# A change to a kernel

A Trainium2 kernel in raw Bass. Each change is traced through the code before it is run; then its result is given, and at the end why.

## The inputs

The reference program's inputs, by name, type and shape:

~~~text
x: float32 [6250, 256]
src: int32 [200000]
dst: int32 [200000]
edge_attr_64: float32 [200000, 64]
edge_weight: float32 [200000]
L0_gnn_weight: float32 [256, 256]
L0_gnn_attn_l: float32 [4, 64]
L0_gnn_attn_r: float32 [4, 64]
L1_gnn_ln_g: float32 [256]
L1_gnn_ln_b: float32 [256]
L1_gnn_Wq: float32 [256, 256]
L1_gnn_bq: float32 [256]
L1_gnn_Wk: float32 [256, 256]
L1_gnn_bk: float32 [256]
L1_gnn_Wv: float32 [256, 256]
L1_gnn_bv: float32 [256]
L1_gnn_Wo: float32 [256, 256]
L1_gnn_bo: float32 [256]
L1_gnn_Wdk: float32 [256, 64]
L1_gnn_bdk: float32 [256]
L1_gnn_Wdv: float32 [256, 64]
L1_gnn_bdv: float32 [256]
~~~

## The kernel

This version passes the check below. Parts that the changes do not touch are left out, as marked.

~~~python
import math
from contextlib import ExitStack
import concourse.bass as bass
from concourse import mybir
P = 128
F32 = mybir.dt.float32
F32R = mybir.dt.float32r
BF16 = mybir.dt.bfloat16
I32 = mybir.dt.int32
U32 = mybir.dt.uint32
ALU = mybir.AluOpType
ACT = mybir.ActivationFunctionType
# ... lines 13 to 16 left out
H = 256
HEADS = 4
DH = H // HEADS
R = 64
LOT = 10
GROUP = 4
BLOCK_TILES = 8
BLOCK = P * BLOCK_TILES
class Turns:
    def __init__(self, eng, name):
        self.eng = eng
        self.now, self.next, self.now16, self.next16 = (
            eng.alloc_register(f"{name}_{x}") for x in ("now", "next", "now16", "next16"))
        self.before, self.after, self.before16 = (eng.alloc_register(f"{name}_{x}") for x in ("before", "after", "before16"))
        for reg, start in ((self.before, 0), (self.now, 1), (self.next, 2), (self.after, 3), (self.before16, 0), (self.now16, 16), (self.next16, 32)):
            eng.reg_mov(reg, start)
        self.tiles, self.tiles_before = (eng.alloc_register(f"{name}_{x}") for x in ("tiles", "tiles_before"))
        self.reached = eng.alloc_register(f"{name}_reached")
        eng.reg_mov(self.tiles, LOT)
        eng.reg_mov(self.tiles_before, 0)
    def tile(self, j):
        return self.eng.snap(self.tiles, min_val=LOT) + (j + 1)
    def tile_before(self, j):
        return self.eng.snap(self.tiles_before, min_val=0) + (j + 1)
    def reach(self, j):
        self.eng.reg_add(self.reached, self.tiles, j + 1)
        return self.reached
    def reach_before(self, j):
        self.eng.reg_add(self.reached, self.tiles_before, j + 1)
        return self.reached
    def step(self):
        self.eng.reg_add(self.tiles, self.tiles, LOT)
        self.eng.reg_add(self.tiles_before, self.tiles_before, LOT)
        for reg, by in ((self.before, 1), (self.now, 1), (self.next, 1), (self.after, 1), (self.before16, 16), (self.now16, 16), (self.next16, 16)):
            self.eng.reg_add(reg, reg, by)
def gnn_kernel(nc, x, src_tiles, dst_tiles, edge_weight_tiles, src_first, dst_first, edge_attr_t,
               weight, attn_l, attn_r, ln_g, ln_b, wqkv_t, bqkv, wo_t, bo, wd_t, bd, out):
    N = x.shape[0]
    E = edge_attr_t.shape[1]
    BLOCKS = -(-E // BLOCK)
    TILES = -(-N // (P * LOT)) * LOT
    NP = TILES * P
    assert NP >= N + P, "a window that starts at the last node stays in the tables"
    LOTS = TILES // LOT
    FULL, REST = N // P, N % P
    TAB = H + 2 * HEADS
# ... lines 63 to 69 stand in the diff
        def keep(name, shape, dt):
            return top.enter_context(nc.sbuf_tensor(name, shape, dt))
        x_sb = keep("x_sb", [P, TILES, H], F32)
        ident = keep("ident", [P, P], F32)
        ident_bf = keep("ident_bf", [P, P], BF16)
        iota = keep("iota", [P, P], F32)
        steps = keep("steps", [P, 64], F32)
        wqkv = keep("wqkv", [P, 2, 3 * H], F32)
        bias_qkv = keep("bias_qkv", [P, 3 * H], F32)
        wo = keep("wo", [P, 2, H], F32)
        bo_rep = keep("bo_rep", [P, H], F32)
        src_idx = keep("src_idx", [P, BLOCKS * BLOCK_TILES], I32)
# ... lines 82 to 88 left out
        with nc.cleanup_on_exit(), ExitStack() as ctx:
            def sb(name, shape, dt):
                return ctx.enter_context(nc.sbuf_tensor(name, shape, dt))
            def psum(name, shape, dt):
                return ctx.enter_context(nc.psum_tensor(name, shape, dt))
            def sem(name):
                return nc.alloc_semaphore(name=name)
# ... lines 96 to 132 left out
            go = sem("go")
            angle_ready, sine_ready, bd_zero = sem("angle_ready"), sem("sine_ready"), sem("bd_zero")
            landed, stored = ([sem(f"{n}{j}") for j in range(LOT)] for n in ("landed", "stored"))
            turned, turned_copied, projected, projected_copied, out_free = (
                sem(n) for n in ("turned", "turned_copied", "projected", "projected_copied", "out_free"))
            with nc.Block() as block:
                @block.sync
                def _(sp):
# ... lines 141 to 149 left out
                    with sp.Fori(0, LOTS) as lot:
                        for j in range(LOT):
                            reached = turn.reach(j)
# ... lines 153 to 165 left out
                def _(pool):
# ... lines 167 to 181 left out
                    def load(row, j, rows):
                        reached = turn.reach_before(j)
# ... lines 184 to 237 left out
                def _(pe):
# ... lines 239 to 242 left out
                    def turn_tile(j, lands):
# ... lines 244 to 246 left out
                        for k in range(2):
                            last = nc.tensor.transpose(turned_ps[:, j % 2, k * P:(k + 1) * P], x_in[:, j, k * P:(k + 1) * P], ident[:])
                        last.then_inc(turned, 1)
                    def lot_products(lands):
                        turn_tile(0, lands[0])
                        for j in range(LOT):
# ... lines 253 to 256 left out
                            for k in range(2):
                                last = nc.tensor.matmul(xt_ps[:, j % 2, 0:TAB], x_t[:, j % 2, k * P:(k + 1) * P], w_ext[:, k, :], start=(k == 0), stop=(k == 1))
# ... lines 259 to 266 left out
                    for part, (a, b) in enumerate(((0, 512), (512, 768))):
                        for k in range(2):
                            last = nc.tensor.matmul(bias_ps[part][:, 0:b - a], b_wide[:, k, :], wqkv[:, k, a:b], start=(k == 0), stop=(k == 1))
                        last.then_inc(bias_done, 1)
                @block.vector
                def _(dve):
# ... lines 273 to 281 left out
                    for a in range(2):
                        for k in range(2):
                            last = nc.vector.tensor_tensor(w_attn[:, a, k, :], w_ext[:, k, 0:H], attn[:, a, :], ALU.mult)
                    then(last)
                    for a in range(2):
                        for k in range(2):
                            last = nc.vector.tensor_reduce(w_ext[:, k, H + a * HEADS:H + (a + 1) * HEADS],
# ... lines 289 to 350 left out
class Scope:
    def __init__(self, nc, ctx, prefix):
        self.nc, self.ctx, self.prefix = nc, ctx, prefix
    def sb(self, name, shape, dt):
        return self.ctx.enter_context(self.nc.sbuf_tensor(self.prefix + name, shape, dt))
    def psum(self, name, shape, dt):
        return self.ctx.enter_context(self.nc.psum_tensor(self.prefix + name, shape, dt))
    def sem(self, name):
        return self.nc.alloc_semaphore(name=self.prefix + name)
    def sems(self, name, n):
        return [self.sem(f"{name}{j}") for j in range(n)]
def layer0(nc, a):
    x_sb, ident, wqkv, bias_qkv, first_idx = (a[n] for n in ("x_sb", "ident", "wqkv", "bias_qkv", "first_idx"))
    xt_tab, q_tab, kv_tab, TILES, LOTS, TAB = (a[n] for n in ("xt_tab", "q_tab", "kv_tab", "TILES", "LOTS", "TAB"))
    with nc.cleanup_on_exit(), ExitStack() as ctx:
        scope = Scope(nc, ctx, "l0_")
        sb, psum, sem, sems = scope.sb, scope.psum, scope.sem, scope.sems
        idx = sb("idx", [P, 2, LOT], I32)
# ... lines 369 to 379 left out
        inverse = sb("inverse", [P, LOT], F32)
        rstd = sb("rstd", [P, LOT], F32)
        shift = sb("shift", [P, LOT], F32)
# ... lines 383 to 389 stand in the diff
        kv_ps = psum("kv_ps", [P, 2, 2 * H], F32)
        src_landed, dst_landed = sems("src_landed", LOT), sems("dst_landed", LOT)
        idx_ready, scored, leaked, topped, centred, exped, totalled, inverted, alpha_ready = (
            sem(n) for n in ("idx_ready", "scored", "leaked", "topped", "centred", "exped", "totalled", "inverted", "alpha_ready"))
        weighed_ready, mixed_ready, sum_ready, stat_ready, x1_ready, stat2_ready, normed_ready = (
            sem(n) for n in ("weighed", "mixed", "sum", "stat", "x1", "stat2", "normed_ready"))
# ... lines 396 to 403 stand in the diff
            @block.gpsimd
            def _(pool):
                turn = Turns(pool, "pool_l0")
                pool.sem_inc(go, 1)
                for s in [idx_ready]:
                    pool.sem_inc(s, 1)
                with pool.Fori(0, LOTS) as lot:
                    pool.wait_ge(scored, turn.now)
                    pool.wait_ge(weighed_ready, turn.tile_before(LOT - 1))
                    nc.gpsimd.tensor_copy(idx[:], first_idx[:, :, bass.ds(lot * LOT, LOT)]).then_inc(idx_ready, 1)
                    pool.wait_ge(go, 1)
                    pool.wait_ge(idx_ready, turn.next)
                    for j in range(LOT):
                        pool.indirect_dma_start(by_src[:, j, :], None, xt_tab,
                                                bass.IndirectOffsetOnAxis(ap=idx[:, 0, j:j + 1], axis=0)).then_inc(src_landed[j], 16)
                        reached = turn.reach_before(j)
                        pool.wait_ge(go, 1)
                        pool.wait_ge(weighed_ready, reached)
                        pool.indirect_dma_start(by_dst[:, j, :], None, xt_tab,
                                                bass.IndirectOffsetOnAxis(ap=idx[:, 1, j:j + 1], axis=0)).then_inc(dst_landed[j], 16)
                    turn.step()
            @block.sync
            def _(sp):
                turn = Turns(sp, "sp_l0")
                sp.sem_inc(out_free, 2 * LOT)
                def release(j):
                    sp.wait_ge(stored[j], turn.now16)
                    sp.wait_ge(stored2[j], turn.now16)
                    sp.sem_inc(out_free, 1)
                with sp.Fori(0, LOTS) as lot:
# ... lines 434 to 440 stand in the diff
                        sp.wait_ge(kv_copied, reached)
                        sp.dma_start(kv_tab[bass.ds(lot * (LOT * P) + j * P, P), :], kv_out[:, j, :]).then_inc(stored2[j], 16)
                        if j >= 4:
                            release(j - 4)
# ... lines 445 to 448 left out
            def _(pe):
                turn = Turns(pe, "pe_l0")
                pe.sem_inc(turned, LOT)
                pe.sem_inc(q_done, LOT)
                pe.sem_inc(kv_done, 2 * LOT)
                with pe.Fori(0, LOTS) as lot:
                    def turn_tile(j):
                        pe.wait_ge(normed_ready, turn.tile(j))
                        wait_slot(pe, turned_copied, j, turn)
                        for k in range(2):
                            last = nc.tensor.transpose(turned_ps[:, j % 2, k * P:(k + 1) * P], normed[:, j, k * P:(k + 1) * P], ident[:])
                        last.then_inc(turned, 1)
                    turn_tile(0)
                    for j in range(LOT):
                        if j + 1 < LOT:
                            turn_tile(j + 1)
                        pe.wait_ge(turned_copied, turn.tile(j))
                        wait_slot(pe, q_copied, j, turn)
                        for k in range(2):
                            last = nc.tensor.matmul(q_ps[:, j % 2, 0:H], normed_t[:, j % 2, k * P:(k + 1) * P], wqkv[:, k, 0:H],
                                                    start=(k == 0), stop=(k == 1))
                        last.then_inc(q_done, 1)
                        wait_slot(pe, kv_copied, j, turn)
                        for k in range(2):
                            last = nc.tensor.matmul(kv_ps[:, j % 2, :], normed_t[:, j % 2, k * P:(k + 1) * P], wqkv[:, k, H:3 * H],
                                                    start=(k == 0), stop=(k == 1))
                        last.then_inc(kv_done, 1)
                    turn.step()
            @block.scalar
            def _(act):
# ... lines 479 to 485 stand in the diff
                    if j >= 2:
                        act.wait_ge(kv_done, turn.tile(j - 2))
# ... lines 488 to 493 stand in the diff
                    nc.scalar.activation(prob[:], score[:], ACT.Exp).then_inc(exped, 1)
                def root(inverses, scales):
                    act.wait_ge(inverses, turn.next)
                    nc.scalar.activation(rstd[:], inverse[:], ACT.Sqrt).then_inc(scales, 1)
                def first_norm(lot):
                    root(inverse_ready, rstd_ready)
                    act.wait_ge(shift_ready, turn.next)
                    for j in range(LOT):
                        nc.scalar.activation(x_sb[:, bass.ds(lot * LOT + j, 1), :].rearrange("p a c -> p (a c)"), summed[:, j, :], ACT.Identity,
                                             bias=shift[:, j:j + 1], scale=rstd[:, j:j + 1]).then_inc(x1_ready, 1)
                def second_norm(lot):
                    root(inverse2_ready, rstd2_ready)
                    act.wait_ge(shift2_ready, turn.next)
                    for j in range(LOT):
                        reached = turn.reach_before(j)
                        act.wait_ge(go, 1)
                        act.wait_ge(turned, reached)
                        nc.scalar.activation(normed[:, j, :],
                                             x_sb[:, bass.ds(lot * LOT + j, 1), :].rearrange("p a c -> p (a c)"), ACT.Identity,
                                             bias=shift[:, j:j + 1], scale=rstd[:, j:j + 1]).then_inc(normed_ready, 1)
                probabilities()
                first_norm(0)
                second_norm(0)
# ... lines 517 to 545 stand in the diff
                        dve.wait_ge(dst_landed[j], turn.now16)
                    nc.vector.tensor_tensor(score[:], by_src[:, :, H:H + HEADS], by_dst[:, :, H + HEADS:], ALU.add).then_inc(scored, 1)
                    dve.wait_ge(scored, turn.next)
                    nc.vector.scalar_tensor_tensor(out=leaky[:], in0=score[:], scalar=SLOPE, in1=score[:], op0=ALU.mult, op1=ALU.max).then_inc(leaked, 1)
# ... lines 550 to 552 left out
                    nc.vector.tensor_tensor(score[:], leaky[:], top_score[:].unsqueeze(2).broadcast_to([P, LOT, HEADS]), ALU.subtract).then_inc(centred, 1)
                    dve.wait_ge(exped, turn.next)
                    nc.vector.tensor_reduce(total[:], prob[:], AX.X, ALU.add).then_inc(totalled, 1)
# ... lines 556 to 558 left out
                    nc.vector.tensor_tensor(leaky[:], prob[:], top_score[:].unsqueeze(2).broadcast_to([P, LOT, HEADS]), ALU.mult).then_inc(alpha_ready, 1)
                    dve.wait_ge(alpha_ready, turn.next)
                def scale_and_shift(aggregated, added_eps, inverses, scales, shifts):
                    dve.wait_ge(aggregated, turn.next)
                    nc.vector.tensor_scalar(shift[:], mean_var[:, :, 1], EPS, None, ALU.add).then_inc(added_eps, 1)
# ... lines 564 to 566 left out
                    nc.vector.scalar_tensor_tensor(out=shift[:], in0=mean_var[:, :, 0], scalar=-1.0, in1=rstd[:], op0=ALU.mult, op1=ALU.mult).then_inc(shifts, 1)
                def mix(lot, lagged):
                    for i in range(LOT + 4):
                        if i < LOT:
                            nc.vector.tensor_tensor(weighed[:, i % 3, :].rearrange("p (h d) -> p h d", h=HEADS),
                                                    by_dst[:, i, 0:H].rearrange("p (h d) -> p h d", h=HEADS),
                                                    leaky[:, i, :].unsqueeze(2).broadcast_to([P, HEADS, DH]), ALU.mult).then_inc(weighed_ready, 1)
                        if 0 <= i - 1 < LOT:
                            j = i - 1
                            dve.wait_ge(weighed_ready, turn.tile(j))
                            nc.vector.tensor_reduce(mixed[:, j % 3, :], weighed[:, j % 3, :].rearrange("p (h d) -> p d h", h=HEADS), AX.X, ALU.add).then_inc(mixed_ready, 1)
                        if 0 <= i - 2 < LOT:
                            j = i - 2
                            dve.wait_ge(mixed_ready, turn.tile(j))
                            dve.wait_ge(x1_ready, turn.tile_before(j))
                            nc.vector.tensor_tensor(summed[:, j, :].rearrange("p (h d) -> p h d", h=HEADS),
                                                    x_sb[:, bass.ds(lot * LOT + j, 1), :].rearrange("p a (h d) -> p (a h) d", h=HEADS),
                                                    mixed[:, j % 3, :].unsqueeze(1).broadcast_to([P, HEADS, DH]), ALU.add).then_inc(sum_ready, 1)
                        if 0 <= i - 3 < LOT:
                            j = i - 3
                            dve.wait_ge(sum_ready, turn.tile(j))
                            nc.vector.bn_stats(stats[:, j, :], summed[:, j, :]).then_inc(stat_ready, 1)
                        if 0 <= i - 4 < LOT:
                            j = i - 4
                            reached = turn.reach(j)
                            dve.wait_ge(go, 1)
                            dve.wait_ge(stat_ready, reached)
# ... lines 594 to 599 stand in the diff
                    dve.wait_ge(normed_ready, turn.tile_before(LOT - 1))
                    mix(lot, lagged)
# ... lines 602 to 607 stand in the diff
                            dve.wait_ge(go, 1)
                            dve.wait_ge(x1_ready, reached)
                            nc.vector.bn_stats(stats[:, i, :], x_sb[:, bass.ds(lot * LOT + i, 1), :].rearrange("p a c -> p (a c)")).then_inc(stat2_ready, 1)
                        if i >= 1:
                            reached = turn.reach(i - 1)
                            dve.wait_ge(go, 1)
                            dve.wait_ge(stat2_ready, reached)
# ... lines 615 to 631 stand in the diff
    q_tab, kv_tab, sum_tab, edge_attr_t, NP, N, E, BLOCKS = (
        a[n] for n in ("q_tab", "kv_tab", "sum_tab", "edge_attr_t", "NP", "N", "E", "BLOCKS"))
    T, G = BLOCK_TILES, GROUP
    HALF = BLOCK // 2
    with nc.cleanup_on_exit(), ExitStack() as ctx:
        scope = Scope(nc, ctx, "e_")
        sb, psum, sem, sems = scope.sb, scope.psum, scope.sem, scope.sems
        attr = sb("attr", [P, 2, HALF], F32)
        high = sb("high", [P, 2, HALF], F32R)
        low = sb("low", [P, 2, HALF], F32R)
# ... lines 642 to 657 stand in the diff
        attn = sb("attn", [P, 2, G], F32)
        sums = sb("sums", [P, H], F32)
        gate_ps = [psum(f"gate_ps{s}", [P, 2 * H], F32) for s in range(2)]
        q_ps = psum("q_ps", [P, T, H], F32)
        hot_ps = psum("hot_ps", [P, G, P], BF16)
        sum_ps = psum("sum_ps", [P, H], F32)
        attr_top, attr_bottom = sems("attr_top", 2), sems("attr_bottom", 2)
        q_landed = sem("q_landed")
# ... lines 666 to 677 stand in the diff
        sums_2 = sem("sums_2")
        go = sem("go")
        zeroed, dummy_gathers, ready = sem("zeroed"), sem("dummy_gathers"), sem("ready")
        def visits(eng, t):
            return eng.value_load(walk[0:1, 0, bass.ds(t, 1)], min_val=1, max_val=-(-N // P))
        def window_row(eng, first, r):
            return nc.s_assert_within(first + r * P, 0, NP - P,
                                      skip_runtime_bounds_check_because="a window starts at or below the largest dst")
# ... lines 686 to 689 left out
        with nc.Block() as block:
            @block.sync
            def _(sp):
                turn = Turns(sp, "sp_e")
                def load_attr(g, first):
                    sp.wait_ge(go, 1)
                    sp.wait_ge(high_ready[g], turn.now)
                    sp.wait_ge(low_ready[g], turn.now)
                    part = edge_attr_t[:, bass.ds(first + g * HALF, HALF)]
# ... lines 699 to 701 left out
                with sp.Fori(0, BLOCKS) as t:
                    n = visits(sp, t)
                    node = sp.value_load(walk[0:1, 1, bass.ds(t, 1)], min_val=0, max_val=N - 1)
                    edge = sp.value_load(walk[0:1, 2, bass.ds(t, 1)], min_val=0, max_val=E - BLOCK)
# ... lines 706 to 713 stand in the diff
                load_attr(0, 0)
            @block.gpsimd
# ... lines 716 to 732 stand in the diff
                nc.gpsimd.memset(low[:].bitcast(F32), 0.0).then_inc(dummy_gathers, 1)
                pool.wait_ge(dummy_gathers, 2)
                nc.gpsimd.memset(low[64:65, :, :].bitcast(F32), 1.0).then_inc(dummy_gathers, 1)
# ... lines 736 to 765 stand in the diff
                for group in (gate_done, q_done, hot_turned):
                    for s in group:
                        pe.sem_inc(s, 1)
                for s in summed_2:
# ... lines 770 to 779 stand in the diff
                    for k in range(g * G, g * G + G):
                        last = nc.tensor.transpose(hot_ps[:, k % G, :], hot[:, k, :], ident_bf[:])
                    last.then_inc(hot_turned[g], 1)
                def gate(k):
                    g = k // G
                    if k % G == 0:
                        pe.wait_ge(high_ready[g], turn.next)
                        pe.wait_ge(low_ready[g], turn.next)
                    if k >= 2:
                        pe.wait_ge(gate_ready[k - 2], turn.next)
                    else:
                        pe.wait_ge(gate_ready[T - 2 + k], turn.now)
                    cols = slice((k % G) * P, (k % G + 1) * P)
                    nc.tensor.matmul(gate_ps[k % 2][:], high[:, g, cols], wd_hi_lo[:], start=True, stop=False)
# ... lines 794 to 808 stand in the diff
                    with pe.Fori(0, n):
                        for g in range(2):
                            for j in range(G):
# ... lines 812 to 817 left out
                        turn.step()
                for k in range(T):
                    segment_sum(k)
# ... lines 821 to 827 stand in the diff
                    act.wait_ge(attr_top[g], landed)
                    act.wait_ge(attr_bottom[g], landed)
                    act.wait_ge(gate_done[G * g + G - 1], used)
                    nc.scalar.copy(tiled(high[:, g, :]), columns(attr[:, g, :])).then_inc(high_ready[g], 1)
                def weigh(k):
                    act.wait_ge(attn_2[k // G], turn.next)
                    act.wait_ge(summed_2[k], turn.now)
# ... lines 835 to 848 stand in the diff
                    act.wait_ge(summed_2[T - 1], turn.next)
# ... lines 850 to 862 stand in the diff
                                weigh(2 * k + 1)
                            tile(k)
                            if k == 1:
                                round_attr(1, turn.now16, turn.now)
# ... lines 867 to 869 left out
                        for k in range(G, T):
# ... lines 871 to 873 left out
                            tile(k)
                            if k == G + 1:
# ... lines 876 to 882 stand in the diff
                        turn.step()
                for k in range(G):
                    weigh(k)
                second_silu()
                for k in range(G, T):
                    weigh(k)
                take_sums()
# ... lines 890 to 930 stand in the diff
                    nc.vector.tensor_tensor(tiled(low[0:R, g, :]), columns(attr[0:R, g, :]), tiled(high[0:R, g, :]), ALU.subtract).then_inc(low_ready[g], 1)
                used_before = [turn.now]
                dve.wait_ge(zeroed, 1)
                low_attr(0, turn.next)
                with dve.Fori(0, BLOCKS) as t:
                    n = visits(dve, t)
                    with dve.Fori(0, n) as r:
                        nc.vector.tensor_scalar(place[:], dst_f[:, bass.ds(t * T, T)], window_f[:, bass.ds(t, 1)],
                                                steps[:, bass.ds(r, 1)], ALU.subtract, ALU.subtract).then_inc(place_ready, 1)
                        for j in range(G):
                            edges(G + j)
                            if j == 0:
                                attend(0)
# ... lines 944 to 952 stand in the diff
                        for j in range(G):
                            edges(j)
                            if j == 0:
                                attend(1)
                                dve.wait_ge(attn_2[0], turn.next)
                                dve.wait_ge(attn_2[1], turn.next)
                                nc.vector.tensor_copy(cut_now[:].rearrange("p g j -> p (g j)"), cut[:, bass.ds(t * T, T)])
# ... lines 960 to 970 left out
def output_stage(nc, a):
    x_sb, ident, wo, bo_rep, sum_tab, out, TILES, LOTS, N = (
        a[n] for n in ("x_sb", "ident", "wo", "bo_rep", "sum_tab", "out", "TILES", "LOTS", "N"))
    with nc.cleanup_on_exit(), ExitStack() as ctx:
        scope = Scope(nc, ctx, "o_")
        sb, psum, sem, sems = scope.sb, scope.psum, scope.sem, scope.sems
        sums = sb("sums", [P, LOT, H], F32)
# ... lines 978 to 988 left out
        landed, stored, go = sems("landed", LOT), sems("stored", LOT), sem("go")
        turned, turned_copied, done, biased, sum_ready, stat_ready, result_ready, result_free = (
            sem(n) for n in ("turned", "turned_copied", "done", "biased", "sum_ready", "stat_ready", "result_ready", "result_free"))
        var_ready, padded, inverse_ready, rstd_ready, shift_ready = (
            sem(n) for n in ("var_ready", "padded", "inverse_ready", "rstd_ready", "shift_ready"))
        with nc.Block() as block:
            @block.sync
            def _(sp):
                turn = Turns(sp, "sp_o")
                with sp.Fori(0, LOTS) as lot:
                    for j in range(LOT):
                        reached = turn.reach_before(j)
# ... lines 1001 to 1005 left out
            def _(pool):
# ... lines 1007 to 1009 left out
                def store(row, j, rows):
                    reached = turn.reach(j)
# ... lines 1012 to 1034 left out
            def _(pe):
# ... lines 1036 to 1038 left out
                def turn_tile(j):
                    pe.wait_ge(landed[j], turn.now16)
                    wait_slot(pe, turned_copied, j, turn)
                    for k in range(2):
                        last = nc.tensor.transpose(turned_ps[:, j % 2, k * P:(k + 1) * P], sums[:, j, k * P:(k + 1) * P], ident[:])
                    last.then_inc(turned, 1)
                with pe.Fori(0, LOTS):
                    turn_tile(0)
                    for j in range(LOT):
# ... lines 1048 to 1051 left out
                        for k in range(2):
                            last = nc.tensor.matmul(out_ps[:, j % 2, 0:H], sums_t[:, j % 2, k * P:(k + 1) * P], wo[:, k, :],
# ... lines 1054 to 1057 left out
            def _(act):
# ... lines 1059 to 1062 left out
                def copy_turned(j):
                    act.wait_ge(turned, turn.tile(j))
                    wait_slot(act, done, j, turn)
                    nc.scalar.copy(sums_t[:, j % 2, :], turned_ps[:, j % 2, 0:H]).then_inc(turned_copied, 1)
# ... lines 1067 to 1132 left out
    tiles = -(-n_nodes // (P * LOT)) * LOT
# ... lines 1134 to 1136 left out
        last = values[n_edges - BLOCK:].reshape(1, 2, P, GROUP)
# ... lines 1138 to 1162 left out
~~~

## The check

Each version is built for the chip and then run in the instruction-level simulator with its race detector on. The run must end, and the outputs must be finite and agree with the reference within bounds. A version can fail by a data race, a semaphore race, a deadlock, NaN or inf, wrong values, a read of memory that it has not written, or a refusal by the build. The simulator fills memory that was never written with NaN and refuses most reads of bytes that still belong to an earlier tile. The race detector takes semaphore waits and drains, with what follows from them, as order. Queue order serves between TensorE's matmuls and transposes, except in the row-tile case below; on another engine it does not order a compute instruction's write after an earlier compute instruction's read, whatever the distance. It also counts as data races, when nothing orders them, two engines on one PSUM bank and 32-partition quadrant, reads included; two matmuls from different row tiles of one tiling mode into one bank and quadrant; and two Pool instructions in which different Q7 cores both read or both write the same 16 partitions, the cores being counted from each operand's start partition. A wait on an engine's compute instruction covers its earlier compute instructions. Most reads of SBUF or PSUM bytes last written under another tensor's name are refused, padding included.

## Change 1, to the kernel above

~~~diff
--- before.py
+++ after.py
@@ -63,7 +63,7 @@
     MASKED = BLOCKS * BLOCK - E
     HALF = BLOCK // 2
     xt_tab = nc.dram_tensor("xt_tab", (NP, TAB), F32, kind="Internal").ap()
-    q_tab = nc.dram_tensor("q_tab", (NP, H), F32, kind="Internal").ap()
+    q_tab = nc.dram_tensor("q_tab", (NP, 2 * H), F32R, kind="Internal").ap()
     kv_tab = nc.dram_tensor("kv_tab", (NP, 2 * H), F32, kind="Internal").ap()
     sum_tab = nc.dram_tensor("sum_tab", (NP, H), F32, kind="Internal").ap()
     with ExitStack() as top:
@@ -383,7 +383,8 @@
         summed = sb("summed", [P, LOT, H], F32)
         normed = sb("normed", [P, LOT, H], F32)
         normed_t = sb("normed_t", [P, 2, 2 * P], F32)
-        q_out = sb("q_out", [P, LOT, H], F32)
+        q_full = sb("q_full", [P, LOT, H], F32)
+        q_out = sb("q_out", [P, LOT, 2 * H], F32R)
         kv_out = sb("kv_out", [P, LOT, 2 * H], F32)
         turned_ps = psum("turned_ps", [P, 2, 512], F32)
         q_ps = psum("q_ps", [P, 2, 512], F32)
@@ -396,8 +397,8 @@
         var_ready, inverse_ready, rstd_ready, shift_ready, var2_ready, inverse2_ready, rstd2_ready, shift2_ready = (
             sem(n) for n in ("var_ready", "inverse_ready", "rstd_ready", "shift_ready", "var2_ready", "inverse2_ready", "rstd2_ready", "shift2_ready"))
         padded, padded2 = sem("padded"), sem("padded2")
-        turned, turned_copied, q_done, kv_done, q_copied, kv_copied, out_free = (
-            sem(n) for n in ("turned", "turned_copied", "q_done", "kv_done", "q_copied", "kv_copied", "out_free"))
+        turned, turned_copied, q_done, kv_done, q_copied, q_high, q_low, kv_copied, out_free = (
+            sem(n) for n in ("turned", "turned_copied", "q_done", "kv_done", "q_copied", "q_high", "q_low", "kv_copied", "out_free"))
         stored, stored2 = sems("stored", LOT), sems("stored2", LOT)
         go = sem("go")
         with nc.Block() as block:
@@ -434,7 +435,7 @@
                     for j in range(LOT):
                         reached = turn.reach(j)
                         sp.wait_ge(go, 1)
-                        sp.wait_ge(q_copied, reached)
+                        sp.wait_ge(q_low, reached)
                         sp.dma_start(q_tab[bass.ds(lot * (LOT * P) + j * P, P), :], q_out[:, j, :]).then_inc(stored[j], 16)
                         reached = turn.reach(j)
                         sp.wait_ge(go, 1)
@@ -479,7 +480,7 @@
                 turn = Turns(act, "act_l0")
                 for s in (exped, rstd_ready, rstd2_ready):
                     act.sem_inc(s, 1)
-                for s in (turned_copied, x1_ready, normed_ready):
+                for s in (turned_copied, x1_ready, normed_ready, q_high):
                     act.sem_inc(s, LOT)
                 def copy_turned(j):
                     act.wait_ge(turned, turn.tile_before(j))
@@ -488,6 +489,9 @@
                     else:
                         act.wait_ge(kv_done, turn.tile_before(LOT - 2 + j))
                     nc.scalar.copy(normed_t[:, j % 2, :], turned_ps[:, j % 2, 0:H]).then_inc(turned_copied, 1)
+                def round_q(j):
+                    act.wait_ge(q_copied, turn.tile_before(j))
+                    nc.scalar.copy(q_out[:, j, 0:H], q_full[:, j, :]).then_inc(q_high, 1)
                 def probabilities():
                     act.wait_ge(centred, turn.next)
                     act.wait_ge(alpha_ready, turn.now)
@@ -517,29 +521,41 @@
                 turn.step()
                 with act.Fori(1, LOTS) as lot:
                     probabilities()
-                    for j in range(6):
-                        copy_turned(j)
+                    for j in range(7):
+                        if j < 6:
+                            copy_turned(j)
+                        if j >= 1:
+                            round_q(j - 1)
                     first_norm(lot)
-                    for j in range(6, LOT):
-                        copy_turned(j)
+                    for j in range(6, LOT + 1):
+                        if j < LOT:
+                            copy_turned(j)
+                        if j >= 7:
+                            round_q(j - 1)
                     second_norm(lot)
                     turn.step()
-                for j in range(LOT):
-                    copy_turned(j)
+                for j in range(LOT + 1):
+                    if j < LOT:
+                        copy_turned(j)
+                    if j >= 1:
+                        round_q(j - 1)
             @block.vector
             def _(dve):
                 turn = Turns(dve, "dve_l0")
                 for s in (scored, leaked, topped, centred, totalled, inverted, alpha_ready, var_ready, padded, inverse_ready, shift_ready,
                           var2_ready, padded2, inverse2_ready, shift2_ready):
                     dve.sem_inc(s, 1)
-                for s in (weighed_ready, mixed_ready, sum_ready, stat_ready, stat2_ready, q_copied, kv_copied):
+                for s in (weighed_ready, mixed_ready, sum_ready, stat_ready, stat2_ready, q_copied, q_low, kv_copied):
                     dve.sem_inc(s, LOT)
                 def evacuate(j):
                     dve.wait_ge(q_done, turn.tile_before(j))
                     dve.wait_ge(out_free, turn.tile_before(j))
-                    nc.vector.tensor_tensor(q_out[:, j, :], q_ps[:, j % 2, 0:H], bias_qkv[:, 0:H], ALU.add).then_inc(q_copied, 1)
+                    nc.vector.tensor_tensor(q_full[:, j, :], q_ps[:, j % 2, 0:H], bias_qkv[:, 0:H], ALU.add).then_inc(q_copied, 1)
                     dve.wait_ge(kv_done, turn.tile(j))
                     nc.vector.tensor_tensor(kv_out[:, j, :], kv_ps[:, j % 2, :], bias_qkv[:, H:3 * H], ALU.add).then_inc(kv_copied, 1)
+                def low_q(j):
+                    dve.wait_ge(q_high, turn.tile_before(j))
+                    nc.vector.tensor_tensor(q_out[:, j, H:2 * H], q_full[:, j, :], q_out[:, j, 0:H], ALU.subtract).then_inc(q_low, 1)
                 def alphas():
                     for j in range(LOT):
                         dve.wait_ge(src_landed[j], turn.now16)
@@ -594,6 +610,8 @@
                             last = nc.vector.bn_aggr(mean_var[:, j, :], stats[:, j, :])
                         if lagged and i >= 2 and i % 2 == 0 and i // 2 - 1 < 6:
                             evacuate(i // 2 - 1)
+                            if i >= 6:
+                                low_q(i // 2 - 3)
                     last.then_inc(var_ready, 1)
                 def front(lot, lagged):
                     alphas()
@@ -602,6 +620,8 @@
                     scale_and_shift(var_ready, padded, inverse_ready, rstd_ready, shift_ready)
                     if lagged:
                         evacuate(6)
+                        low_q(4)
+                        low_q(5)
                     for i in range(LOT + 1):
                         if i < LOT:
                             reached = turn.reach(i)
@@ -615,17 +635,24 @@
                             last = nc.vector.bn_aggr(mean_var[:, i - 1, :], stats[:, i - 1, :])
                         if lagged and i == 5:
                             evacuate(7)
+                            low_q(6)
                     last.then_inc(var2_ready, 1)
                     scale_and_shift(var2_ready, padded2, inverse2_ready, rstd2_ready, shift2_ready)
                     if lagged:
                         evacuate(8)
+                        low_q(7)
                         evacuate(9)
+                        low_q(8)
+                        low_q(9)
                     turn.step()
                 front(0, False)
                 with dve.Fori(1, LOTS) as lot:
                     front(lot, True)
-                for j in range(LOT):
-                    evacuate(j)
+                for j in range(LOT + 1):
+                    if j < LOT:
+                        evacuate(j)
+                    if j >= 1:
+                        low_q(j - 1)
 def edge_stage(nc, a):
     ident_bf, iota, steps, src_idx, dst_f, cut, window_f, walk, wd_hi_lo, wd_bias = (
         a[n] for n in ("ident_bf", "iota", "steps", "src_idx", "dst_f", "cut", "window_f", "walk", "wd_hi_lo", "wd_bias"))
@@ -642,16 +669,13 @@
         idx = sb("idx", [P, T], I32)
         kv = sb("kv", [P, T, 2 * H], F32)
         gates = sb("gates", [P, T, 2 * H], F32)
-        q_win = sb("q_win", [P, H], F32)
-        q_high = sb("q_high", [P, H], F32R)
-        q_low = sb("q_low", [P, H], F32R)
+        q_win = sb("q_win", [P, 2 * H], F32R)
         place = sb("place", [P, T], F32)
         hot = sb("hot", [P, T, P], BF16)
         hot_t = sb("hot_t", [P, T, P], F32R)
         weighed_hot = sb("weighed_hot", [P, T, P], F32)
-        qk = sb("qk", [P, 2, H], F32)
+        gated = sb("gated", [P, T, 2 * H], F32)
         product = sb("product", [P, H], F32)
-        message = sb("message", [P, T, H], F32)
         dot = sb("dot", [P, 2, G], F32)
         silu_dot = sb("silu_dot", [P, 2, G], F32)
         cut_now = sb("cut_now", [P, 2, G], F32)
@@ -666,12 +690,10 @@
         kv_landed = sems("kv_landed", T)
         added = sem("added")
         high_ready, low_ready = sems("high_ready", 2), sems("low_ready", 2)
-        q_high_ready, q_low_ready, idx_ready, place_ready = (
-            sem(n) for n in ("q_high_ready", "q_low_ready", "idx_ready", "place_ready"))
+        idx_ready, place_ready = sems("idx_ready", 2), sem("place_ready")
         gate_done, gate_ready, q_done = (sems(n, T) for n in ("gate_done", "gate_ready", "q_done"))
         hot_ready, hot_turned, hot_t_ready = (sems(n, 2) for n in ("hot_ready", "hot_turned", "hot_t_ready"))
-        qk_ready, message_ready, kv_used = (sems(n, T) for n in ("qk_ready", "message_ready", "kv_used"))
-        dot_ready = sems("dot_ready", 2)
+        gated_ready, dotted = (sems(n, T) for n in ("gated_ready", "dotted"))
         silu_first, silu_second_2 = sem("silu_first"), sem("silu_second_2")
         attn_2 = sems("attn_2", 2)
         weighed_2, summed_2 = sems("weighed_2", T), sems("summed_2", T)
@@ -706,8 +728,7 @@
                     with sp.Fori(0, n) as r:
                         load_attr(0, edge)
                         sp.wait_ge(go, 1)
-                        sp.wait_ge(q_high_ready, turn.now)
-                        sp.wait_ge(q_low_ready, turn.now)
+                        sp.wait_ge(q_done[T - 1], turn.now)
                         sp.dma_start(q_win[:], q_tab[bass.ds(window_row(sp, node, r), P), :]).then_inc(q_landed, 16)
                         load_attr(1, edge)
                         turn.step()
@@ -716,17 +737,29 @@
             def _(pool):
                 turn = Turns(pool, "pool_e")
                 pool.sem_inc(go, 1)
-                row_before = pool.alloc_register("pool_row_before")
+                row_before, row_two_before = (pool.alloc_register(f"pool_{n}") for n in ("row_before", "row_two_before"))
                 pool.reg_mov(row_before, 0)
-                pool.sem_inc(idx_ready, 1)
+                pool.reg_mov(row_two_before, 0)
+                for s in idx_ready:
+                    pool.sem_inc(s, 1)
                 def gather(k):
                     pool.indirect_dma_start(kv[:, k, :], None, kv_tab,
                                             bass.IndirectOffsetOnAxis(ap=idx[:, k:k + 1], axis=0)).then_inc(kv_landed[k], 16)
-                def add_sums():
+                def gather_group(g, t):
+                    tiles = range(g * G, (g + 1) * G)
+                    for k in tiles:
+                        pool.wait_ge(kv_landed[k], turn.now16)
+                    nc.gpsimd.tensor_copy(idx[:, g * G:(g + 1) * G], src_idx[:, bass.ds(t * T + g * G, G)]).then_inc(idx_ready[g], 1)
                     pool.wait_ge(go, 1)
-                    pool.wait_ge(sums_2, turn.next)
-                    pool.wait_ge(added, turn.now16)
-                    row = nc.s_assert_within(pool.snap(row_before), 0, NP - P,
+                    pool.wait_ge(idx_ready[g], turn.next)
+                    for k in tiles:
+                        pool.wait_ge(go, 1)
+                        pool.wait_ge(gated_ready[k], turn.now)
+                        gather(k)
+                def add_sums(row, ready):
+                    pool.wait_ge(go, 1)
+                    pool.wait_ge(sums_2, ready)
+                    row = nc.s_assert_within(pool.snap(row), 0, NP - P,
                                              skip_runtime_bounds_check_because="it is a window's first row")
                     pool.dma_start(sum_tab[bass.ds(row, P), :], sums[:], accum_op=ALU.add).then_inc(added, 16)
                 nc.gpsimd.tensor_copy(idx[:], src_idx[:, 0:T]).then_inc(dummy_gathers, 1)
@@ -736,30 +769,24 @@
                 pool.wait_ge(dummy_gathers, 3)
                 nc.gpsimd.memset(low[96:97, :, :].bitcast(F32), 1.0).then_inc(zeroed, 1)
                 pool.wait_ge(zeroed, 1)
-                for k in range(G, T):
+                for k in range(T):
                     gather(k)
                 pool.wait_ge(ready, 1)
-                pool.dma_start(sum_tab[0:P, :], sums[:], accum_op=ALU.add).then_inc(added, 16)
                 with pool.Fori(0, BLOCKS) as t:
                     n = visits(pool, t)
                     node = pool.value_load(walk[0:1, 1, bass.ds(t, 1)], min_val=0, max_val=N - 1)
                     with pool.Fori(0, n) as r:
-                        for k in range(G, T):
-                            pool.wait_ge(kv_landed[k], turn.now16)
-                        nc.gpsimd.tensor_copy(idx[:], src_idx[:, bass.ds(t * T, T)]).then_inc(idx_ready, 1)
-                        pool.wait_ge(go, 1)
-                        pool.wait_ge(idx_ready, turn.next)
-                        for k in range(T):
-                            pool.wait_ge(go, 1)
-                            pool.wait_ge(kv_used[k], turn.now)
-                            gather(k)
-                        add_sums()
+                        gather_group(0, t)
+                        add_sums(row_two_before, turn.now)
+                        gather_group(1, t)
+                        pool.reg_mov(row_two_before, row_before)
                         pool.reg_mov(row_before, window_row(pool, node, r))
                         turn.step()
-                add_sums()
+                add_sums(row_two_before, turn.now)
+                add_sums(row_before, turn.next)
                 pool.wait_ge(added, turn.next16)
                 for k in range(T):
-                    pool.wait_ge(kv_landed[k], turn.now16 if k >= G else turn.before16)
+                    pool.wait_ge(kv_landed[k], turn.now16)
             @block.tensor
             def _(pe):
                 turn = Turns(pe, "pe_e")
@@ -770,10 +797,10 @@
                     pe.sem_inc(s, 1)
                 def segment_sum(k):
                     pe.wait_ge(weighed_2[k], turn.next)
-                    pe.wait_ge(message_ready[k], turn.now)
+                    pe.wait_ge(gated_ready[k], turn.now)
                     if k == 0:
                         pe.wait_ge(sums_2, turn.now)
-                    nc.tensor.matmul(sum_ps[:], weighed_hot[:, k, :], message[:, k, :], start=(k == 0), stop=(k == T - 1)).then_inc(summed_2[k], 1)
+                    nc.tensor.matmul(sum_ps[:], weighed_hot[:, k, :], gated[:, k, H:2 * H], start=(k == 0), stop=(k == T - 1)).then_inc(summed_2[k], 1)
                 def turn_hot(g):
                     pe.wait_ge(hot_ready[g], turn.next)
                     pe.wait_ge(hot_t_ready[1 - g], turn.next if g else turn.now)
@@ -794,15 +821,13 @@
                     nc.tensor.matmul(gate_ps[k % 2][:], low[:, g, cols], wd_bias[:], start=False, stop=True).then_inc(gate_done[k], 1)
                 def gather_q(k):
                     if k == 0:
-                        pe.wait_ge(q_high_ready, turn.next)
-                        pe.wait_ge(q_low_ready, turn.next)
+                        pe.wait_ge(q_landed, turn.now16)
                     if k % G == 0:
                         pe.wait_ge(hot_t_ready[k // G], turn.next)
                     if k % 2 == 0:
-                        pe.wait_ge(qk_ready[k], turn.now)
-                        pe.wait_ge(qk_ready[k + 1], turn.now)
-                    nc.tensor.matmul(q_ps[:, k, :], hot_t[:, k, :], q_high[:], start=True, stop=False)
-                    nc.tensor.matmul(q_ps[:, k, :], hot_t[:, k, :], q_low[:], start=False, stop=True).then_inc(q_done[k], 1)
+                        pe.wait_ge(dotted[k + 1], turn.now)
+                    nc.tensor.matmul(q_ps[:, k, :], hot_t[:, k, :], q_win[:, 0:H], start=True, stop=False)
+                    nc.tensor.matmul(q_ps[:, k, :], hot_t[:, k, :], q_win[:, H:2 * H], start=False, stop=True).then_inc(q_done[k], 1)
                 pe.wait_ge(ready, 1)
                 with pe.Fori(0, BLOCKS) as t:
                     n = visits(pe, t)
@@ -821,7 +846,7 @@
             @block.scalar
             def _(act):
                 turn = Turns(act, "act_e")
-                for group in (hot_t_ready, gate_ready, high_ready, [q_high_ready, silu_first, silu_second_2, sums_2], weighed_2):
+                for group in (hot_t_ready, gate_ready, high_ready, [silu_first, silu_second_2, sums_2], weighed_2):
                     for s in group:
                         act.sem_inc(s, 1)
                 def round_attr(g, landed, used):
@@ -835,14 +860,14 @@
                     nc.scalar.activation(weighed_hot[:, k, :], hot[:, k, :], ACT.Copy, scale=attn[:, k // G, k % G:k % G + 1]).then_inc(weighed_2[k], 1)
                 def tile(k):
                     act.wait_ge(gate_done[k], turn.next)
-                    act.wait_ge(kv_used[k], turn.now)
+                    act.wait_ge(gated_ready[k], turn.now)
                     nc.scalar.activation(gates[:, k, :], gate_ps[k % 2][:], ACT.Silu).then_inc(gate_ready[k], 1)
                 def copy_hot(g):
                     act.wait_ge(hot_turned[g], turn.next)
                     act.wait_ge(q_done[g * G + G - 1], turn.now)
                     nc.scalar.copy(hot_t[:, g * G:(g + 1) * G, :], hot_ps[:]).then_inc(hot_t_ready[g], 1)
                 def second_silu():
-                    act.wait_ge(dot_ready[1], turn.now)
+                    act.wait_ge(dotted[T - 1], turn.now)
                     act.wait_ge(attn_2[1], turn.now)
                     nc.scalar.activation(silu_dot[:, 1, :], dot[:, 1, :], ACT.Silu).then_inc(silu_second_2, 1)
                 def take_sums():
@@ -850,13 +875,11 @@
                     act.wait_ge(added, turn.now16)
                     nc.scalar.copy(sums[:], sum_ps[:]).then_inc(sums_2, 1)
                 act.wait_ge(ready, 1)
+                nc.scalar.preload_act_table(ACT.Silu)
                 round_attr(0, turn.now16, turn.now)
                 with act.Fori(0, BLOCKS) as t:
                     n = visits(act, t)
                     with act.Fori(0, n):
-                        act.wait_ge(q_landed, turn.now16)
-                        act.wait_ge(q_done[T - 1], turn.now)
-                        nc.scalar.copy(q_high[:], q_win[:]).then_inc(q_high_ready, 1)
                         for k in range(G):
                             if k < 2:
                                 weigh(2 * k)
@@ -876,7 +899,7 @@
                                 round_attr(0, turn.next16, turn.next)
                             if k == G + 2:
                                 copy_hot(1)
-                        act.wait_ge(dot_ready[0], turn.next)
+                        act.wait_ge(dotted[G - 1], turn.next)
                         act.wait_ge(attn_2[0], turn.next)
                         nc.scalar.activation(silu_dot[:, 0, :], dot[:, 0, :], ACT.Silu).then_inc(silu_first, 1)
                         take_sums()
@@ -890,41 +913,36 @@
             @block.vector
             def _(dve):
                 turn = Turns(dve, "dve_e")
-                for group in ([place_ready, q_low_ready, dot_ready[0]], low_ready, hot_ready, attn_2,
-                              qk_ready[:G], message_ready[:G], kv_used[:G]):
+                for group in ([place_ready], low_ready, hot_ready, attn_2, gated_ready[:G], dotted[:G]):
                     for s in group:
                         dve.sem_inc(s, 1)
-                for t in (hot, silu_dot, cut_now, gates, message, sums, q_ps):
+                for t in (hot, silu_dot, cut_now, gates, gated, sums, q_ps):
                     last = nc.vector.memset(t[:], 0.0)
                 last.then_inc(ready, 1)
                 def edges(k):
                     g = k // G
                     done = turn.now if g else turn.next
-                    dve.wait_ge(kv_used[(k - 2) % T], turn.next if 2 <= k < G else turn.now)
-                    dve.wait_ge(kv_landed[k], turn.now16)
-                    dve.wait_ge(q_done[k + 1 - k % 2], done)
-                    nc.vector.tensor_tensor(qk[:, k % 2, :], kv[:, k, 0:H], q_ps[:, k, :], ALU.mult).then_inc(qk_ready[k], 1)
+                    dve.wait_ge(kv_landed[k], turn.now16 if g else turn.next16)
                     dve.wait_ge(gate_ready[k], done)
                     dve.wait_ge(summed_2[k], done)
-                    nc.vector.tensor_tensor(message[:, k, :], kv[:, k, H:2 * H], gates[:, k, H:2 * H], ALU.mult).then_inc(message_ready[k], 1)
-                    dve.wait_ge(qk_ready[k], done)
+                    nc.vector.tensor_tensor(gated[:, k, :], kv[:, k, :], gates[:, k, :], ALU.mult).then_inc(gated_ready[k], 1)
+                    dve.wait_ge(q_done[k + 1 - k % 2], done)
+                    dve.wait_ge(gated_ready[k], done)
                     if k % G == 0:
                         dve.wait_ge(silu_second_2 if g else silu_first, turn.now)
-                    nc.vector.tensor_tensor_reduce(product[:], qk[:, k % 2, :], gates[:, k, 0:H], 1.0, 0.0,
-                                                   ALU.mult, ALU.add, dot[:, g, k % G:k % G + 1]).then_inc(kv_used[k], 1)
-                    if k % G == G - 1:
-                        dve.wait_ge(kv_used[k], done)
-                        dve.sem_inc(dot_ready[g], 1)
+                    nc.vector.tensor_tensor_reduce(product[:], gated[:, k, 0:H], q_ps[:, k, :], 1.0, 0.0,
+                                                   ALU.mult, ALU.add, dot[:, g, k % G:k % G + 1]).then_inc(dotted[k], 1)
                 def attend(g):
                     dve.wait_ge(silu_second_2 if g else silu_first, turn.next if g else turn.now)
                     for k in range(G):
                         dve.wait_ge(weighed_2[g * G + k], turn.now)
                     nc.vector.tensor_tensor(attn[:, g, :], silu_dot[:, g, :], cut_now[:, g, :], ALU.mult).then_inc(attn_2[g], 1)
                 def one_hot(g):
+                    tiles = slice(g * G, (g + 1) * G)
                     for k in range(g * G, (g + 1) * G):
                         dve.wait_ge(weighed_2[k], turn.next)
-                        last = nc.vector.tensor_scalar(hot[:, k, :], iota[:], place[:, k:k + 1], None, ALU.is_equal)
-                    last.then_inc(hot_ready[g], 1)
+                    nc.vector.tensor_tensor(hot[:, tiles, :], iota[:].unsqueeze(1).broadcast_to([P, G, P]),
+                                            place[:, tiles].unsqueeze(2).broadcast_to([P, G, P]), ALU.is_equal).then_inc(hot_ready[g], 1)
                 def low_attr(g, used):
                     dve.wait_ge(high_ready[g], used)
                     dve.wait_ge(gate_done[G * g + G - 1], used_before[0])
@@ -944,9 +962,6 @@
                                 dve.wait_ge(place_ready, turn.next)
                             if j == 1:
                                 one_hot(0)
-                            if j == 0:
-                                dve.wait_ge(q_high_ready, turn.next)
-                                nc.vector.tensor_tensor(q_low[:], q_win[:], q_high[:], ALU.subtract).then_inc(q_low_ready, 1)
                             if j == 2:
                                 used_before[0] = turn.now
                                 low_attr(1, turn.next)
~~~

### Trace

1. Hunks in order.
- `q_tab` widens to `(NP, 2 * H)`, F32R.
- Layer0: new `q_full` F32, `q_out` becomes `[P, LOT, 2H]` F32R, new sems `q_high`, `q_low`; SP stores after `q_low`.
- Act gains `round_q`; DVE gains `low_q` and writes `q_full` in `evacuate`.
- Edge stage: `q_win` becomes F32R 2H; `q_high`, `q_low`, `qk`, `message` go; `gated` `[P,T,2H]` arrives.
- Sems: `idx_ready` becomes a pair; `gated_ready`, `dotted` replace `qk_ready`, `message_ready`, `kv_used`, `dot_ready`.
- SP's q load waits `q_done[T-1]`. Pool gathers per group, with `add_sums` between. PE, Act and DVE waits are renamed; `one_hot` becomes one instruction; a Silu table preload is added.

2. Layer0 q chain, tile j of lot L. Sems start at LOT, and DVE's `tile_before(j)` in the iteration that handles the previous lot is the target for that lot. The step adds LOT; `tiles` starts at 10, `tiles_before` at 0. After the first `front(0)`, `tiles`=20, `tiles_before`=10. `evacuate(0)` in lot 1 raises `q_copied` from 10 to 11; `round_q(0)` waits `tile_before(0)`=11 and raises `q_high` to 11; `low_q(0)` waits 11 and raises `q_low` to 11. SP waits `reach(j)` with `tiles`=10, so 11. The counts agree. SP's own `turn` starts at lot 0, consistent with `release` on `now16`.

3. Does anything overwrite `q_full[:, j]` while Act still reads it? The next `evacuate(j)` follows `out_free >= tile_before(j)`, which SP raises after `stored[j]`. The store waits `q_low`, which waits `q_high`. With 2*LOT initial, lot 1 needs 11 and passes; lot 2 needs 21, the release of lot 0 tile 0. This orders Act's read, DVE's read and the DMA before reuse. `round_q` overwriting `q_out[:, j, 0:H]` follows `q_copied`, which follows `out_free`. `low_q` writing the upper half is ordered through the same chain.

4. Can the new order deadlock? In DVE's mix, evacuate(0..5) occurs at i=2,4,..,12, and low_q(i//2-3) at i=6,8,10,12: tiles 0,1,2,3. Act: copy_turned(0), copy_turned(1), round_q(0), ..., copy_turned(5), round_q(4), then j=6: round_q(5), then first_norm. `copy_turned(j)` for j>=2 waits `kv_done` `tile_before(j-2)`, a PE product. PE for tile j issues `turn_tile(j+1)` first, which waits on a slot of turned_copied for j-1, already given. PE q for j waits q_copied j-2, given by evacuate(j-2). low_q(0) at i=6 needs round_q(0), after copy_turned(1) which needs only initial kv counts: fine. low_q(1) at i=8 needs copy_turned(2), which needs kv_done(0): fine. low_q(3) at i=12 needs copy_turned(4), kv_done(2), needing q/kv_copied(0): fine.

5. After mix, `scale_and_shift` of the first norm waits rstd from Act `first_norm`, which comes after round_q(5). That needs evacuate(5), done at i=12, and copy_turned(5), needing kv_done(3). Fine. Then DVE evacuate(6): q_done(6) needs turned_copied(6), which Act issues only after `first_norm`. Act's x1 there needs shift, already issued by DVE. PE q(6) comes after turn_tile(7), which waits slot 5 copied: fine. low_q(4), low_q(5) have round_q(5) done. DVE then reads x1. At i=5 evacuate(7) and low_q(6): Act round_q(6) is in its j=7 pass, after copy_turned(7), needing kv_done(5). Evacuate(7) needs turned_copied(7), then PE's turn_tile(8) waits slot 6 copied. Fine. Act j=8: copy_turned(8) needs kv_done(6), round_q(7) needs evacuate(7). j=9: copy_turned(9) needs kv_done(7), round_q(8) needs evacuate(8).

6. Act's `second_norm` follows round_q(9) at j=LOT. It waits `inverse2_ready` from DVE. DVE's second `scale_and_shift` waits `rstd2_ready`, shown by `root(inverse2_ready, rstd2_ready)` and by `in1=rstd[:]` in the shift instruction. The order is: DVE sits in `scale_and_shift(var2_ready, ...)` waiting for rstd2, before issuing evacuate(8). Act, before reaching root for the second norm, executes the range 6..LOT: at j=9 `round_q(8)` waits `q_copied >= tile_before(8)`.

7. Values in lot 1: `q_copied` starts at 10 and DVE has done evacuate(0..7), giving 18. `tile_before(8)` is 10+9=19. Act waits for 19. DVE waits for `rstd2_ready`. Is that wait really inside the helper? Its printed body is: add EPS to `shift` (`added_eps`), hidden lines 564 to 566, then `in1=rstd[:]` producing `shifts`. The sem arguments `inverses` and `scales` are otherwise unused in the printed part; `scales` is what Act increments after writing rstd. The DVE instruction reads rstd, and `mean_var`, so it must wait `scales`; without it the passing kernel would race. The hidden lines must hold that wait, and evacuate(8) comes later in DVE order.

8. Could the passing kernel have the same cycle? Before, Act did copy_turned(6..9) only. copy_turned(9) waits `kv_done` tile 7; PE kv(7) needs kv_copied(5) and q_copied(5), both present. Hence no dependence on evacuate(8), and `second_norm` followed. The change alone adds `round_q(8)` and `round_q(9)` ahead of it.

9. Is the first trip reached? `act.Fori(1, LOTS)` runs when LOTS > 1. N is 6250, which gives LOTS = 5, and the loops and the lag exist for several lots. On trip 1 DVE has issued evacuate 0 to 7 (i=2..12 gives 0..5, then 6, then 7 at i=5). Act blocks on 19 with 18 present. DVE blocks on rstd2 `turn.next`: the initial 1, plus second_norm(0), is 2, while DVE's turn in trip 1 has next=3. Nothing else increments `q_copied` or `rstd2_ready`. The cycle holds on every schedule.

10. Edge stage, briefly. In `gather_group`, the gather waits `gated_ready[k]` `now`; k<G starts at 1 by DVE. For k>=G, iteration 1 needs the first `edges(G+j)`, which uses `kv_landed` now16=16 from the pre-gather. `edges(j)` uses next16 for the first group: pre-gather 16 plus the loop gather 32. Counts agree.

11. `q_win` is rewritten after `q_done[T-1] >= now`; iteration 1 has the initial 1 from PE. PE waits `q_landed` now16. `dotted[k+1]` now guards a q_ps pair, but DVE `edges` of tile k+1 completes after tile k, and a wait on a compute instruction covers earlier compute instructions on that engine. `add_sums(row_two_before, turn.now)` with `sums_2` initially 1 adds zeroed sums to row 0; Act's `added >= now16` then passes after it. Pool's add follows a wait on only half the gathers: gather_group(0) needs `gated_ready[k] >= now` from the previous trip. No earlier fault appears here, and this stage runs after layer0.

12. Forecast: before the stall, no unordered access appears in layer0 (step 3), and F32R writes come from engine outputs that round. The first failure should be the cycle of steps 6 to 9: Act in `round_q(8)` waiting on DVE's `evacuate(8)`, DVE in `scale_and_shift` waiting on Act's `second_norm`. It depends on one wait in the left-out lines 564 to 566, which the read of `rstd` requires. A deadlock is expected.

Verdict before the run: it deadlocks (chance of passing: 4 in 100).

### Result

The version was refused by the build.

~~~text
ValueError: only gpsimd can initiate dmas that cast (dtypes that differ, or float32r to float32r), but attempted to cast in_=AP(tensor=SBTensorHandle(name='l0_q_out', shape=VecI64([128, 10, 512]), dtype=dt.float32r, base_partition=0, manual_sbuf_range=None, manual_base_name=None, donated_from=None), offset=0, ap=[[5120, 128], [1, 512]], const_val=None, runtime_checks=(), dep_tracking_offset=None) to out=AP(tensor=DRamTensorHandle(name='q_tab', shape=VecI64([6400, 512]), dtype=dt.float32r, base_partition=0, manual_sbuf_range=None, manual_base_name=None, donated_from=None), offset=RuntimeValue(val=BinaryOp(left=RuntimeValue(val=BinaryOp(left=RuntimeValue(val=RegisterHandles(handles=(RegisterHandle(name="SP_SP___fori_1441_i_snap_1444", engine=SP),)), min_val=0, max_val=4, guaranteed_mod_val=0, out_of_modulus=1), right=RuntimeValue(val=1280, min_val=1280, max_val=1280, guaranteed_mod_val=0, 
  line 1175, in kernel: gnn_kernel(nc, **args, out=out)
  line 343, in gnn_kernel: layer0(nc, locals())
  line 426, in layer0: @block.sync
  line 439, in _: sp.dma_start(q_tab[bass.ds(lot * (LOT * P) + j * P, P), :], q_out[:, j, :]).then_inc(stored[j], 16)
~~~

## Trying a fix

The message names the SP store of `l0_q_out` `[128, 10, 512]` into `q_tab` `[6400, 512]`, both float32r; its text is cut inside the destination's offset. Only gpsimd may start a casting DMA, and float32r to float32r counts as one. The change set this off by typing `q_tab` and `q_out` F32R. The load into the F32R `q_win` on SP has the same slip. The halves are already rounded by `round_q` and `low_q`, so a repair has to move their bytes as F32 on both sides: an F32 table and `.bitcast(F32)` on both SBUF operands keep the queues and all waits. The refusal also hid the cycle of steps 6 to 9, with 6400 rows giving five lots; `round_q(8)` and `round_q(9)` must follow `second_norm`.

~~~diff
--- before.py
+++ after.py
@@ -64,5 +64,5 @@
     HALF = BLOCK // 2
     xt_tab = nc.dram_tensor("xt_tab", (NP, TAB), F32, kind="Internal").ap()
-    q_tab = nc.dram_tensor("q_tab", (NP, 2 * H), F32R, kind="Internal").ap()
+    q_tab = nc.dram_tensor("q_tab", (NP, 2 * H), F32, kind="Internal").ap()
     kv_tab = nc.dram_tensor("kv_tab", (NP, 2 * H), F32, kind="Internal").ap()
     sum_tab = nc.dram_tensor("sum_tab", (NP, H), F32, kind="Internal").ap()
@@ -437,5 +437,5 @@
                         sp.wait_ge(go, 1)
                         sp.wait_ge(q_low, reached)
-                        sp.dma_start(q_tab[bass.ds(lot * (LOT * P) + j * P, P), :], q_out[:, j, :]).then_inc(stored[j], 16)
+                        sp.dma_start(q_tab[bass.ds(lot * (LOT * P) + j * P, P), :], q_out[:, j, :].bitcast(F32)).then_inc(stored[j], 16)
                         reached = turn.reach(j)
                         sp.wait_ge(go, 1)
@@ -528,10 +528,11 @@
                             round_q(j - 1)
                     first_norm(lot)
-                    for j in range(6, LOT + 1):
-                        if j < LOT:
-                            copy_turned(j)
-                        if j >= 7:
+                    for j in range(6, LOT):
+                        copy_turned(j)
+                        if 7 <= j < 9:
                             round_q(j - 1)
                     second_norm(lot)
+                    for j in (8, 9):
+                        round_q(j)
                     turn.step()
                 for j in range(LOT + 1):
@@ -730,5 +731,5 @@
                         sp.wait_ge(go, 1)
                         sp.wait_ge(q_done[T - 1], turn.now)
-                        sp.dma_start(q_win[:], q_tab[bass.ds(window_row(sp, node, r), P), :]).then_inc(q_landed, 16)
+                        sp.dma_start(q_win[:].bitcast(F32), q_tab[bass.ds(window_row(sp, node, r), P), :]).then_inc(q_landed, 16)
                         load_attr(1, edge)
                         turn.step()
~~~

All DMAs of q now have F32 on both sides, so none casts. Act reaches `second_norm` after `round_q(7)`, which needs only `evacuate(7)`; DVE then issues `evacuate(8)` and its `low_q(8)` finds `round_q(8)` later on Act, with `q_high` counted in the old order. The main risks are a build rule on F32R matmul operands filled by an F32 DMA, though `low` is already set through such a view, and edge-stage SBUF, which grows by about 5 KiB per partition for `gated`. Chance of passing: 75 in 100.

The patched version passed the check.

The run confirms that the patched version passes, though not on a chip. The patch cures the refusal for the check. The hunk moving `round_q(8)` and `round_q(9)` was not tested alone, and the cycle rests on left-out lines 564 to 566. "must follow `second_norm`" is false: issuing `evacuate(8)` and `evacuate(9)` before the second `scale_and_shift` could also break it. "has to move their bytes as F32 on both sides" is also false: the message lets gpsimd issue a DMA that casts, so moving the two DMAs to gpsimd, with their waits, was another way past this refusal.

## Why change 1 failed

A DMA from float32r to float32r counts as a cast, and only gpsimd may issue one. The build's message states this, and the Trainium skill's page "DMA: Bandwidth & Descriptors" agrees: a float32r source is read as float32, and casting belongs to SWDGE. Before the change `q_out`, `q_tab` and `q_win` were all F32, and the rounded `q_high` and `q_low` were made on chip, after the load.

On a chip. The build refuses this version, so no program exists and nothing reaches a chip.

The trace in hindsight. Steps 2 and 3 followed the store's semaphores but never compared the dtypes of its two ends with the queue that issues it. Step 11 did the same for `q_win`, checking only its waits. Step 12 closed the dtype with "F32R writes come from engine outputs that round", which says nothing of the DMA. The printed `F32R` declarations beside `sp.dma_start`, together with the skill's cast rule, showed the refusal, and a build refusal comes before any stall.

Step 4 misquotes a wait: the printed line is `act.wait_ge(kv_done, turn.tile(j - 2))`, not `tile_before(j-2)`. With `kv_done` seeded at 20, tile 0 in trip 1 needs 21. The conclusion there is unaffected.

No run showed the cycle of steps 6 to 9. Its count holds, 18 against 19 in `q_copied`, and it is likely a real second fault. The patched version lacks it: Act reaches `second_norm` after `round_q(7)`, which needs 18, and waits for `evacuate(8)` only afterwards.

To carry over. When a change alters the dtype of a DRAM table or an SBUF buffer, check every `dma_start` on it for the dtype at each end and the issuing queue. Dtypes that differ make the DMA a cast, and so does float32r to float32r; only gpsimd may issue a cast.
